# A change to a kernel

A Trainium2 kernel in raw Bass. Each change is traced through the code before it is run; then its result is given, and at the end why.

## The inputs

From the reference program:

~~~python
kernel_name = 'mk_gnn_preln_d2_gnn_r8_c8a63d'
~~~

The reference program's inputs, by name, type and shape:

~~~text
x: float32 [12500, 128]
src: int32 [400000]
dst: int32 [400000]
edge_type_8: int32 [400000]
edge_weight: float32 [400000]
L0_gnn_W1: float32 [257, 128]
L0_gnn_b1: float32 [128]
L0_gnn_W2: float32 [128, 128]
L0_gnn_b2: float32 [128]
L0_gnn_U1: float32 [256, 128]
L0_gnn_c1: float32 [128]
L0_gnn_U2: float32 [128, 128]
L0_gnn_c2: float32 [128]
L1_gnn_weight: float32 [4, 128, 128]
L1_gnn_w_comp: float32 [8, 4]
L1_gnn_root_weight: float32 [128, 128]
L1_gnn_bias: float32 [128]
~~~

## The kernel

This version passes the check below. Parts that the changes do not touch are left out, as marked.

~~~python
import concourse.bass as bass
from concourse import mybir
from contextlib import ExitStack
P = 128
GT = 4
GE = GT * P
GPI = 8
TPI = GT * GPI
PPI = GPI // 2
TURN = 2 * GPI
BATCH = 4
AHEAD = 12
HOT = 2
LOGW = 6
W = 1 << LOGW
GPL = 16
LEAD = 4
PPL = GPL // 2
QUAD = 2
BANKS = 4
OCT = 4
BEHIND = 11
def after(eng, sem, n):
    if not (isinstance(n, int) and n <= 0):
        eng.wait_ge(sem, n)
def there(k):
    return not (isinstance(k, int) and k < 0)
def gnn(nc, x, dst, first, last, src_cols, dst_cols, next_cols, type_cols, w, W1, b1, W2, b2, U1, c1, U2, c2,
        basis, comp_t, root, bias, out, n_real):
    fp32, bf16, i32 = mybir.dt.float32, mybir.dt.bfloat16, mybir.dt.int32
    ALU, ACT, AX = mybir.AluOpType, mybir.ActivationFunctionType, mybir.AxisListType
    NP, D = x.shape
    NT = NP // P
    ET = src_cols.shape[1]
    EP = ET * P
    ITERS = ET // TPI
    NGRP = ITERS * GPI
    NPAIR = NGRP // 2
    NB, _, _ = basis.shape
    NR = comp_t.shape[1]
    CH = 7
    NCH = NT // CH
    CW = CH * P
    CA = 4 * P
    MP = 112
    MG = NGRP // MP
    HALF = 2 * GE
    EPS = 1e-5
    LOW = 3.0e38
    FAR = 2.0 ** 20
    assert NT % (2 * CH) == 0 and 7 * MG * GE // 2 <= NP and NGRP % MP == 0 and D == P and ITERS >= 3 and NCH >= 8
    p_tab = nc.dram_tensor("p_tab", (NP, D), fp32).ap()
    q_tab = nc.dram_tensor("q_tab", (NP + W, D), fp32).ap()
    h2_tab = nc.dram_tensor("h2_tab", (NP, D), fp32).ap()
    marks = nc.dram_tensor("marks", (2, EP), bf16).ap()
    relc_tab = nc.dram_tensor("relc_tab", (P, ET), bf16).ap()
    p_rows = p_tab.rearrange("(t p) d -> p t d", p=P)
    q_rows = q_tab[0:NP, :].rearrange("(t p) d -> p t d", p=P)
    h2_rows = h2_tab.rearrange("(t p) d -> p t d", p=P)
    x_rows = x.rearrange("(t p) d -> p t d", p=P)
    out_rows = out.rearrange("(t p) d -> p t d", p=P)
    ctx = ExitStack()
    def sem(name):
        return ctx.enter_context(nc.semaphore(name))
    def tensors(stack, tag=""):
        def sb(name, shape, dt):
            return stack.enter_context(nc.sbuf_tensor(name + tag, shape, dt))
        def ps(name, shape):
            return stack.enter_context(nc.psum_tensor(name + tag, shape, fp32))
        return sb, ps
    def row(v):
        return v.rearrange("(a n) -> a n", a=1)
    def col(v):
        return v.rearrange("(n a) -> n a", a=1)
    def flat(v):
        return v.rearrange("p a d -> p (a d)")
    def pairs(eng, step, lead=1):
        for i in range(lead):
            for u in range(2):
                step(i, u)
        with eng.Fori(lead, NCH // 2 - 1) as i:
            for u in range(2):
                step(i, u)
        for u in range(2):
            step(NCH // 2 - 1, u)
    def sweep(eng, step):
        for s in range(TURN):
            step(0, s)
        with eng.Fori(1, NGRP // TURN - 1) as i:
            for s in range(TURN):
                step(i, s)
        for s in range(TURN):
            step(NGRP // TURN - 1, s)
    def marks_memory(work):
        n = MG * GE
        dI, pI = work[:, 0:n + 1].bitcast(i32), work[:, n:2 * n].bitcast(i32)
        b16 = work[:, 2 * n:2 * n + 3 * n // 2].bitcast(bf16)
        return dI, pI, b16[:, 0:n], b16[:, n:2 * n], b16[:, 2 * n:3 * n]
    def marks_sync(sp, m, base_b):
        dI, pI, cont, lowm, relb = m
        rows = dst[0:EP].rearrange("(p e) -> p e", p=MP)
        sp.dma_start(dI[0:MP, 1:MG * GE + 1], dst[1:EP + 1].rearrange("(p e) -> p e", p=MP)).then_inc(dst_loaded, 16)
        sp.dma_start(dI[0:MP, 0:1], rows[:, 0:1], allow_slow_non_contiguous=True).then_inc(prev_loaded, 16)
        sp.dma_start(base_b[:, :], first.partition_broadcast(P)).then_inc(base_loaded, 16)
    def marks_sync_store(sp, m, wide=False):
        dI, pI, cont, lowm, relb = m
        sp.wait_ge(mark_step, 4 if wide else 3)
        sp.dma_start(marks[0, :].rearrange("(p e) -> p e", p=MP), relb[0:MP, :]).then_inc(marks_stored, 16)
        sp.dma_start(marks[1, :].rearrange("(p e) -> p e", p=MP), lowm[0:MP, :]).then_inc(marks_stored, 16)
    def marks_sync_cols(sp, m):
        dI, pI, cont, lowm, relb = m
        sp.dma_start(dI[:, 0:ET], dst_cols).then_inc(cols_loaded, 16)
        sp.dma_start(pI[:, 0:ET], next_cols).then_inc(next_loaded, 16)
    def marks_sync_end(sp, relc):
        sp.wait_ge(cols_step, 2)
        sp.dma_start(relc_tab, relc).then_inc(relc_stored, 16)
        sp.wait_ge(marks_stored, 32)
        sp.wait_ge(relc_stored, 16)
    def marks_vector(dve, m, wide=False):
        dL = m[0][0:MP, :]
        cont, lowm, relb = (v[0:MP, :] for v in m[2:5])
        dI, pI = dL[:, 1:MG * GE + 1], dL[:, 0:MG * GE]
        g3 = lambda v: v.rearrange("p (g e) -> p g e", e=GE)
        base = g3(dI)[:, :, 0:1].to_broadcast([MP, MG, GE])
        dve.wait_ge(dst_loaded, 16)
        dve.wait_ge(prev_loaded, 16)
        nc.vector.tensor_tensor(cont, dI, pI, ALU.is_equal).then_inc(mark_step, 1)
        dve.wait_ge(mark_step, 1)
        nc.vector.tensor_scalar(lowm, cont, -1.0, LOW, ALU.add, ALU.mult).then_inc(mark_step, 1)
        dve.wait_ge(shift_set, 1)
        nc.vector.scalar_tensor_tensor(out=g3(relb), in0=g3(dI), scalar=shift[0:MP, 0:1], in1=base,
                                       op0=ALU.add, op1=ALU.subtract).then_inc(mark_step, 1)
        if wide:
            dve.wait_ge(mark_step, 2)
            last = g3(dI)[:, :, GE - 1:GE].to_broadcast([MP, MG, GE])
            nc.vector.tensor_tensor(g3(cont), g3(dI), last, ALU.not_equal).then_inc(wide_step, 1)
            dve.wait_ge(wide_step, 1)
            nc.vector.tensor_scalar(cont, cont, FAR, W - 0.5, ALU.mult, ALU.add).then_inc(wide_step, 1)
            dve.wait_ge(wide_step, 2)
            dve.wait_ge(mark_step, 3)
            nc.vector.tensor_tensor(relb, relb, cont, ALU.min).then_inc(mark_step, 1)
    def marks_vector_places(dve, m, base_b, relc):
        dcol, ncol = m[0][:, 0:ET], m[1][:, 0:ET]
        islast = m[2][:, 0:ET]
        g3 = lambda v: v.rearrange("p (g t) -> p g t", t=GT)
        dve.wait_ge(cols_loaded, 16)
        dve.wait_ge(next_loaded, 16)
        dve.wait_ge(base_loaded, 16)
        nc.vector.tensor_tensor(islast, dcol, ncol, ALU.not_equal).then_inc(cols_step, 1)
        nc.vector.scalar_tensor_tensor(out=g3(relc), in0=g3(dcol), scalar=shift[:, 0:1],
                                       in1=base_b[:, :].unsqueeze(2).to_broadcast([P, NGRP, GT]),
                                       op0=ALU.add, op1=ALU.subtract).then_inc(cols_step, 1)
    def marks_vector_lasts(dve, m, relc, relL):
        dve.wait_ge(cols_step, 2)
        nc.vector.scalar_tensor_tensor(out=relL[:, :], in0=relc, scalar=1.0, in1=m[2][:, 0:ET],
                                       op0=ALU.add, op1=ALU.mult).then_inc(cols_step, 1)
        dve.wait_ge(cols_step, 3)
        nc.vector.tensor_scalar(relL[:, :], relL[:, :], -1.0, None, ALU.add).then_inc(cols_step, 1)
        dve.wait_ge(cols_step, 4)
    with ctx:
        keep, _ = tensors(ctx)
        aggT = keep("aggT", [P, NP + W], fp32)
        ident = keep("ident", [P, P], fp32)
        idx0 = keep("idx0", [P, ET], i32)
        win = keep("win", [1, NGRP], i32)
        lane = keep("lane", [P, W], fp32)
        pidx = keep("pidx", [P, 1], fp32)
        shift = keep("shift", [P, 1], fp32)
        npass = keep("npass", [1, 1], i32)
        work = aggT
        dst_loaded = sem("dst_loaded")
        prev_loaded = sem("prev_loaded")
        base_loaded = sem("base_loaded")
        cols_loaded = sem("cols_loaded")
        next_loaded = sem("next_loaded")
        mark_step = sem("mark_step")
        cols_step = sem("cols_step")
        marks_stored = sem("marks_stored")
        relc_stored = sem("relc_stored")
        shift_set = sem("shift_set")
        wide_step = sem("wide_step")
        mark_sems = [dst_loaded, prev_loaded, base_loaded, cols_loaded, next_loaded, mark_step, cols_step,
                     marks_stored, relc_stored, shift_set, wide_step]
        hT = keep("hT", [P, NT * P], fp32)
        estack = ctx.enter_context(ExitStack())
        ekeep, _ = tensors(estack)
        relL = ekeep("relL", [P, ET], bf16)
        with ExitStack() as ph:
            sb, ps = tensors(ph)
            FIRST = 6
            xa = sb("xa0", [P, NT, D], fp32)
            w1a = sb("w1a", [P, D], fp32)
            stat = sb("stat", [P, 2, CH, 6], fp32)
            mv = sb("mv", [P, 2, CH, 2], fp32)
            std = sb("std", [P, 2, CH], fp32)
            rstd = sb("rstd", [P, 2, CH], fp32)
            nmr = sb("nmr", [P, 2, CH], fp32)
            epsc = sb("epsc", [P, 1], fp32)
            hn = sb("hn", [P, 2, CH, D], fp32)
            pr = sb("pr", [P, 2, CW], fp32)
            psH = ps("psH", [P, 2, 1024])
            psP = ps("psP0", [P, 2, 1024])
            x_loaded = [sem(f"x_loaded{n}") for n in range(NCH)]
            w1_loaded = sem("w1_loaded")
            idx_loaded = sem("idx_loaded")
            win_loaded = sem("win_loaded")
            ident_zeroed = sem("ident_zeroed")
            ident_ready = sem("ident_ready")
            eps_ready = sem("eps_ready")
            stats_done = sem("stats_done")
            moments_done = sem("moments_done")
            std_done = sem("std_done")
            rstd_done = sem("rstd_done")
            scaled = sem("scaled")
            normed = sem("normed")
            h_transposed = sem("h_transposed")
            h_kept = sem("h_kept")
            p_done = sem("p_done")
            p_copied = sem("p_copied")
            p_stored = [sem(f"p_stored{n}") for n in range(2)]
            with nc.Block() as block:
                @block.sync
                def _(sp):
                    def load(k):
                        sp.dma_start(xa[:, k * CH:(k + 1) * CH, :], x_rows[:, k * CH:(k + 1) * CH, :]).then_inc(x_loaded[k], 16)
                    load(0)
                    sp.dma_start(w1a[:, :], W1[0:D, :]).then_inc(w1_loaded, 16)
                    for k in range(1, FIRST):
                        load(k)
                    sp.dma_start(win[:, :], row(first)).then_inc(win_loaded, 16)
                    for k in range(NCH):
                        if k + FIRST < NCH:
                            load(k + FIRST)
                        if k + FIRST == NCH:
                            sp.dma_start(idx0[:, :], src_cols).then_inc(idx_loaded, 16)
                        sp.wait_ge(p_copied, k + 1)
                        sp.dma_start(p_rows[:, k * CH:(k + 1) * CH, :],
                                     pr[:, k % 2, :].rearrange("p (t d) -> p t d", t=CH)).then_inc(p_stored[k % 2], 16)
                    sp.wait_ge(idx_loaded, 16)
                    sp.wait_ge(win_loaded, 16)
                    for u in range(2):
                        sp.wait_ge(p_stored[u], 16 * (NCH // 2))
                @block.gpsimd
                def _(pool):
                    pool.memset(ident[:, :], 0.0).then_inc(ident_zeroed, 1)
                    pool.wait_ge(ident_zeroed, 1)
                    pool.affine_select(out=ident[:, :], in_=ident[:, :], compare_op=ALU.not_equal, fill=1.0,
                                       base=0, pattern=[[-1, P]], channel_multiplier=1).then_inc(ident_ready, 1)
                    pool.iota(lane[:, :], pattern=[[1, W]], base=0, channel_multiplier=0,
                              allow_small_or_imprecise_dtypes=True)
                    pool.iota(pidx[:, :], pattern=[[0, 1]], base=0, channel_multiplier=1,
                              allow_small_or_imprecise_dtypes=True)
                    pool.memset(shift[:, :], 0.0).then_inc(shift_set, 1)
                @block.scalar
                def _(act):
                    act.wait_ge(eps_ready, 1)
                    def deviation(k):
                        act.wait_ge(moments_done, k + 1)
                        nc.scalar.activation(std[:, k % 2, :], mv[:, k % 2, :, 1], ACT.Sqrt, bias=epsc[:, 0:1], scale=1.0).then_inc(std_done, 1)
                    def norm(k):
                        act.wait_ge(scaled, k + 1)
                        if k >= 2:
                            act.wait_ge(h_transposed, k - 1)
                        for t in range(CH):
                            ins = nc.scalar.activation(hn[:, k % 2, t, :], xa[:, k * CH + t, :], ACT.Relu,
                                                       bias=nmr[:, k % 2, t:t + 1], scale=rstd[:, k % 2, t:t + 1])
                        ins.then_inc(normed, 1)
                    def keep(k):
                        act.wait_ge(h_transposed, k + 1)
                        nc.scalar.activation(hT[:, k * CW:(k + 1) * CW], psH[:, k % 2, 0:CW], ACT.Copy).then_inc(h_kept, 1)
                    deviation(0)
                    for k in range(NCH):
                        if k + 1 < NCH:
                            deviation(k + 1)
                        norm(k)
                        if k >= 1:
                            keep(k - 1)
                    keep(NCH - 1)
                @block.tensor
                def _(pe):
                    pe.wait_ge(ident_ready, 1)
                    pe.wait_ge(w1_loaded, 16)
                    def turn(k):
                        pe.wait_ge(normed, k + 1)
                        if k >= 2:
                            pe.wait_ge(h_kept, k - 1)
                        for t in range(CH):
                            ins = nc.tensor.transpose(psH[:, k % 2, t * P:(t + 1) * P], hn[:, k % 2, t, :], ident[:, :])
                        ins.then_inc(h_transposed, 1)
                    def project(k):
                        pe.wait_ge(h_kept, k + 1)
                        if k >= 2:
                            pe.wait_ge(p_copied, k - 1)
                        for t in range(CH):
                            a = k * CW + t * P
                            ins = nc.tensor.matmul(psP[:, k % 2, t * P:(t + 1) * P], hT[:, a:a + P], w1a[:, :], start=True, stop=True)
                        ins.then_inc(p_done, 1)
                    for k in range(NCH):
                        turn(k)
                        if k >= 1:
                            project(k - 1)
                    project(NCH - 1)
                @block.vector
                def _(dve):
                    nc.vector.memset(epsc[:, :], EPS).then_inc(eps_ready, 1)
                    def moments(k):
                        dve.wait_ge(x_loaded[k], 16)
                        for t in range(CH):
                            ins = nc.vector.bn_stats(stat[:, k % 2, t, :], xa[:, k * CH + t, :])
                        ins.then_inc(stats_done, 1)
                        dve.wait_ge(stats_done, k + 1)
                        for t in range(CH):
                            ins = nc.vector.bn_aggr(mv[:, k % 2, t, :], stat[:, k % 2, t, :])
                        ins.then_inc(moments_done, 1)
                    def scale(k):
                        dve.wait_ge(std_done, k + 1)
                        if k >= 2:
                            dve.wait_ge(normed, k - 1)
                        nc.vector.reciprocal(rstd[:, k % 2, :], std[:, k % 2, :]).then_inc(rstd_done, 1)
                        dve.wait_ge(rstd_done, k + 1)
                        dve.wait_ge(moments_done, k + 1)
                        nc.vector.scalar_tensor_tensor(out=nmr[:, k % 2, :], in0=mv[:, k % 2, :, 0], scalar=-1.0, in1=rstd[:, k % 2, :],
                                                       op0=ALU.mult, op1=ALU.mult).then_inc(scaled, 1)
                    def copy(k):
                        dve.wait_ge(p_done, k + 1)
                        if k >= 2:
                            dve.wait_ge(p_stored[k % 2], 16 * (k // 2))
                        nc.vector.tensor_copy(pr[:, k % 2, :], psP[:, k % 2, 0:CW]).then_inc(p_copied, 1)
                    moments(0)
                    moments(1)
                    for k in range(NCH):
                        scale(k)
                        if k >= 2:
                            copy(k - 2)
                        if k + 2 < NCH:
                            moments(k + 2)
                    copy(NCH - 2)
                    copy(NCH - 1)
        consts_loaded = sem("consts_loaded")
        w1c_loaded = sem("w1c_loaded")
        agg_zeroed = sem("agg_zeroed")
        idx_ready = sem("idx_ready")
        gathered = [sem(f"gathered{n}") for n in range(GPI)]
        places_loaded = [sem(f"places_loaded{n}") for n in range(GPI // 2)]
        masks_loaded = [sem(f"masks_loaded{n}") for n in range(GPI // 2)]
        rows_loaded = [sem(f"rows_loaded{n}") for n in range(GPI // 2)]
        onehot_ready = sem("onehot_ready")
        z_done = sem("z_done")
        relu_done = sem("relu_done")
        msg_done = sem("msg_done")
        scanned = sem("scanned")
        back_done = sem("back_done")
        picks_ready = sem("picks_ready")
        picked = sem("picked")
        added = sem("added")
        tail_loaded = sem("tail_loaded")
        place_ready = sem("place_ready")
        w1b_loaded = sem("w1b_loaded")
        pad_zeroed = sem("pad_zeroed")
        pad_stored = sem("pad_stored")
        lasts_loaded = sem("lasts_loaded")
        q_done = sem("q_done")
        q_copied = sem("q_copied")
        q_stored = [sem(f"q_stored{n}") for n in range(2)]
        pass_step = sem("pass_step")
        edge_sems = [tail_loaded, place_ready, consts_loaded, w1c_loaded, agg_zeroed, idx_ready, *gathered, *rows_loaded, *places_loaded,
                     *masks_loaded, onehot_ready, z_done, relu_done, msg_done, scanned, back_done,
                     picks_ready, picked, added]
        def clear(sems):
            with nc.Block() as block:
                @block.gpsimd
                def _(pool):
                    pool.dma_reset()
                    for s in sems:
                        pool.sem_clear(s)
        def max_edges(tag, again, wide=False):
            WQ = W + wide
            with ExitStack() as ph:
                sb, ps = tensors(ph, tag)
                G = sb("G", [P, GPI, GT, D], fp32)
                Qw = sb("Qw", [WQ + 1, GPI, D], fp32)
                oh = sb("oh", [WQ + 1, GPI, GE], fp32)
                Z = sb("Z", [P, 2, GE], fp32)
                R = sb("R", [P, 2, GE], fp32)
                O = sb("O", [P, 2, GE], fp32)
                E = sb("E", [P, 2, GT, W], fp32)
                pl = sb("pl", [WQ, GPI // 2, HALF], bf16)
                mk = sb("mk", [P, GPI // 2, HALF], bf16)
                idxs = sb("idxs", [P, TURN, GT], i32)
                assert NGRP % TURN == 0
                w2 = sb("w2", [P, D], fp32)
                b1c = sb("b1c", [P, 1], fp32)
                b2b = sb("b2b", [P, D], fp32)
                place = sb("place", [P, 1], fp32)
                if wide:
                    tail = sb("tail", [1, NGRP], i32)
                psZ = ps("psZ", [P, 2, GE])
                psM = ps("psM", [P, 2, GE])
                psB = ps("psB", [P, 2, GE])
                psE = ps("psE", [P, 2, GE])
                opening = not again and not wide
                if opening:
                    w1b = sb("w1b", [P, D], fp32)
                    zrow = sb("zrow", [W, D], fp32)
                    relc = sb("relc", [P, ET], bf16)
                    base_b = sb("base_b", [P, NGRP], i32)
                    ends = sb("ends", [1, NGRP], i32)
                    m = marks_memory(work[:, :])
                    qrow = [flat(Z[:, :, :])[:, 0:CW], flat(O[:, :, :])[:, 0:CW]]
                    psQ = [flat(psM[:, :, :]), flat(psB[:, :, :])]
                with nc.Block() as block:
                    @block.sync
                    def _(sp):
                        if opening:
                            sp.dma_start(w1b[:, :], W1[D:2 * D, :]).then_inc(w1b_loaded, 16)
                            marks_sync(sp, m, base_b)
                            sp.dma_start(ends[:, :], row(last)).then_inc(lasts_loaded, 16)
                            marks_sync_store(sp, m)
                            marks_sync_cols(sp, m)
                            sp.wait_ge(pad_zeroed, 1)
                            sp.dma_start(q_tab[NP:NP + W, :], zrow[:, :]).then_inc(pad_stored, 16)
                        for s in range(GPI):
                            sp.dma_start(Qw[WQ:WQ + 1, s, :], W1[2 * D:2 * D + 1, :]).then_inc(w1c_loaded, 16)
                        sp.dma_start(w2[:, :], W2).then_inc(consts_loaded, 16)
                        sp.dma_start(b1c[:, :], col(b1)).then_inc(consts_loaded, 16)
                        sp.dma_start(b2b[:, :], b2.partition_broadcast(P)).then_inc(consts_loaded, 16)
                        if wide:
                            sp.dma_start(tail[:, :], row(last)).then_inc(tail_loaded, 16)
                            sp.wait_ge(tail_loaded, 16)
                        if opening:
                            for u in range(2):
                                sp.wait_ge(q_stored[u], 16 * (NCH // 2))
                            sp.wait_ge(pad_stored, 16)
                            sp.wait_ge(marks_stored, 32)
                        def step(i, s):
                            k, r = TURN * i + s, s % GPI
                            if there(k - GPI):
                                sp.wait_ge(z_done, k - GPI + 1 + (s % 2 == 0))
                            sp.nop(nofuse=True)
                            r0 = sp.value_load(win[0:1, bass.ds(k, 1)], min_val=0, max_val=NP)
                            sp.dma_start(Qw[0:W, r, :], q_tab[bass.ds(r0, W), :]).then_inc(rows_loaded[r // 2], 16)
                            if wide:
                                r1 = sp.value_load(tail[0:1, bass.ds(k, 1)], min_val=0, max_val=NP)
                                sp.dma_start(Qw[W:WQ, r, :], q_tab[bass.ds(r1, 1), :]).then_inc(rows_loaded[r // 2], 16)
                            if s % 2 == 0:
                                h = r // 2
                                sp.dma_start(oh[WQ:WQ + 1, r:r + 2, :].rearrange("p a e -> p (a e)"),
                                             row(w)[:, bass.ds(k * GE, HALF)]).then_inc(rows_loaded[h], 16)
                                if there(k - GPI):
                                    sp.wait_ge(scanned, k - GPI + 3)
                                    sp.nop(nofuse=True)
                                sp.dma_start(pl[:, h, :], marks[0, bass.ds(k * GE, HALF)].partition_broadcast(WQ)
                                             ).then_inc(places_loaded[h], 16)
                                sp.dma_start(mk[:, h, :], marks[1, bass.ds(k * GE, HALF)].partition_broadcast(P)
                                             ).then_inc(masks_loaded[h], 16)
                        sweep(sp, step)
                        if opening:
                            marks_sync_end(sp, relc[:, :])
                    @block.gpsimd
                    def _(pool):
                        if opening:
                            pool.memset(zrow[:, :], 0.0).then_inc(pad_zeroed, 1)
                        def step(i, s):
                            k, r = TURN * i + s, s % GPI
                            if s % BATCH == 0:
                                pool.wait_ge(idx_ready, TURN // BATCH * i + s // BATCH + 1)
                                pool.nop(nofuse=True)
                            if there(k - GPI):
                                pool.wait_ge(z_done, k - GPI + 1)
                                pool.nop(nofuse=True)
                            for j in range(GT):
                                pool.indirect_dma_start(G[:, r, j, :], None, p_tab,
                                                        bass.IndirectOffsetOnAxis(ap=idxs[:, s, j:j + 1], axis=0)
                                                        ).then_inc(gathered[r], 16)
                        sweep(pool, step)
                    @block.tensor
                    def _(pe):
                        if opening:
                            pe.wait_ge(w1b_loaded, 16)
                            for k in range(NCH):
                                if k >= 2:
                                    pe.wait_ge(q_copied, k - 1)
                                for t in range(CH):
                                    a = k * CW + t * P
                                    ins = nc.tensor.matmul(psQ[k % 2][:, t * P:(t + 1) * P], hT[:, a:a + P], w1b[:, :],
                                                           start=True, stop=True)
                                ins.then_inc(q_done, 1)
                        pe.wait_ge(consts_loaded, 48)
                        pe.wait_ge(w1c_loaded, 16 * GPI)
                        def z(i, s):
                            k, b, r = TURN * i + s, s % 2, s % GPI
                            n = TURN // GPI * i + s // GPI
                            pe.wait_ge(gathered[r], 16 * GT * (n + 1))
# ... lines 494 to 531 left out
                    def _(act):
                        if opening:
                            for k in range(NCH):
                                act.wait_ge(q_done, k + 1)
                                if k >= 2:
                                    act.wait_ge(q_stored[k % 2], 16 * (k // 2))
                                nc.scalar.activation(qrow[k % 2], psQ[k % 2][:, 0:CW], ACT.Copy).then_inc(q_copied, 1)
                                act.wait_ge(q_copied, k + 1)
                                act.dma_start(q_rows[:, k * CH:(k + 1) * CH, :],
                                              qrow[k % 2].rearrange("p (t d) -> p t d", t=CH)).then_inc(q_stored[k % 2], 16)
                            for u in range(2):
                                act.wait_ge(q_stored[u], 16 * (NCH // 2))
                        act.wait_ge(consts_loaded, 48)
                        def step(i, s):
                            k, b = TURN * i + s, s % 2
                            act.wait_ge(z_done, k + 1)
                            if there(k - 2):
                                act.wait_ge(msg_done, k - 1)
                            nc.scalar.activation(Z[:, b, :], psZ[:, b, :], ACT.Relu, bias=b1c[:, 0:1]).then_inc(relu_done, 1)
                        sweep(act, step)
                    @block.vector
                    def _(dve):
# ... lines 554 to 578 left out
                        def picks(k, b):
                            dve.wait_ge(back_done, k + 1)
                            if there(k - 2):
                                dve.wait_ge(picked, k - 1)
                            nc.vector.tensor_tensor(O[:, b, :].rearrange("p (j d) -> p j d", j=GT),
                                                    psB[:, b, :].rearrange("p (j d) -> p j d", j=GT),
                                                    b2b[:, :].unsqueeze(1).to_broadcast([P, GT, D]), ALU.add)
                            nc.vector.tensor_tensor(E[:, b, :, :], lane[:, :].unsqueeze(1).to_broadcast([P, GT, W]),
                                                    relL[:, bass.ds(k * GT, GT)].unsqueeze(2).to_broadcast([P, GT, W]),
                                                    ALU.is_equal).then_inc(picks_ready, 1)
                        def add(k, b):
                            dve.wait_ge(picked, k + 1)
                            after(dve, added, k)
                            dve.nop(nofuse=True)
                            r0 = dve.value_load(win[0:1, bass.ds(k, 1)], min_val=0, max_val=NP)
                            to = aggT[:, bass.ds(r0, W)]
                            nc.vector.tensor_tensor(to, psE[:, b, 0:W], to, ALU.add).then_inc(added, 1)
                        for s in range(0, AHEAD, BATCH):
                            indices(0, s)
                        if opening:
                            marks_vector(dve, m)
                            marks_vector_places(dve, m, base_b, relc[:, :])
                            marks_vector_lasts(dve, m, relc[:, :], relL)
                            dve.wait_ge(marks_stored, 32)
                            dve.wait_ge(lasts_loaded, 16)
                            nc.vector.tensor_tensor(ends[:, :], ends[:, :], win[:, :], ALU.subtract).then_inc(pass_step, 1)
                            dve.wait_ge(pass_step, 1)
                            nc.vector.tensor_reduce(npass[0:1, 0:1], ends[:, :], AX.X, ALU.max).then_inc(pass_step, 1)
                            dve.wait_ge(pass_step, 2)
                            nc.vector.tensor_scalar(npass[0:1, 0:1], npass[0:1, 0:1], LOGW, None, ALU.logical_shift_right).then_inc(pass_step, 1)
                            dve.wait_ge(pass_step, 3)
                            nc.vector.tensor_scalar(npass[0:1, 0:1], npass[0:1, 0:1], 1.0, None, ALU.add).then_inc(pass_step, 1)
                            dve.wait_ge(pass_step, 4)
                        if not again:
                            nc.vector.memset(aggT[:, 0:NP + W], 0.0).then_inc(agg_zeroed, 1)
                        dve.wait_ge(place_ready, 1)
                        for s in range(HOT):
                            onehot(0, s)
                        dve.wait_ge(consts_loaded, 48)
                        if not again:
                            dve.wait_ge(agg_zeroed, 1)
                        def step(i, s):
                            k = TURN * i + s
                            if not (isinstance(k, int) and k + HOT >= NGRP):
                                onehot(i + (s + HOT) // TURN, (s + HOT) % TURN)
                            if s % BATCH == 0 and not (isinstance(k, int) and k + AHEAD >= NGRP):
                                indices(i + (s + AHEAD) // TURN, (s + AHEAD) % TURN)
                            if there(k - 1):
                                scan(i - (s == 0), (s + TURN - 1) % TURN)
                            if there(k - 2):
                                picks(k - 2, s % 2)
                            if there(k - 3):
                                add(k - 3, (s + 1) % 2)
                        sweep(dve, step)
                        scan(NGRP // TURN - 1, TURN - 1)
                        picks(NGRP - 2, 0)
                        add(NGRP - 3, 1)
                        picks(NGRP - 1, 1)
                        add(NGRP - 2, 0)
                        add(NGRP - 1, 1)
        win_moved = sem("win_moved")
        def move_windows(tag, relL=None, wide=False):
            with ExitStack() as ph:
                sb, _ = tensors(ph, tag)
                if relL is None:
                    spare = hT
                    relL = sb("relLm", [P, ET], bf16)
                else:
                    spare = sb("spare", [P, 7 * MG * GE // 2], fp32)
                relc = sb("relcm", [P, ET], bf16)
                base_b = sb("basem", [P, NGRP], i32)
                m = marks_memory(spare[:, :])
                with nc.Block() as block:
                    @block.sync
                    def _(sp):
                        marks_sync(sp, m, base_b)
                        marks_sync_store(sp, m, wide)
                        marks_sync_cols(sp, m)
                        marks_sync_end(sp, relc[:, :])
                    @block.vector
                    def _(dve):
                        step = 0 if wide else W
                        nc.vector.tensor_scalar(win[0:1, :], win[0:1, :], float(step), float(NP), ALU.add, ALU.min).then_inc(win_moved, 1)
                        nc.vector.tensor_scalar(shift[:, :], shift[:, :], -float(step), None, ALU.add).then_inc(shift_set, 1)
                        marks_vector(dve, m, wide)
                        marks_vector_places(dve, m, base_b, relc[:, :])
                        marks_vector_lasts(dve, m, relc[:, :], relL)
        def enter():
            for eng in (nc.sync, nc.gpsimd, nc.tensor, nc.scalar, nc.vector):
                eng.nop(nofuse=True)
        def passes():
            return nc.values_load(npass[0:1, 0:1], min_val=1, max_val=NP // W + 1)
        max_edges("", False)
        more = passes()
        with nc.If(more > 1):
            enter()
            clear(mark_sems + edge_sems)
            move_windows("_w", relL, True)
            max_edges("_w", False, True)
            with nc.Fori(1, more):
                clear(mark_sems + edge_sems)
                move_windows("_a", relL)
                max_edges("_a", True)
        nc.end_ifs()
        estack.close()
        xkeep, _ = tensors(ctx)
        xa = xkeep("xa", [P, NT, D], fp32)
        with ExitStack() as ph:
            sb, ps = tensors(ph)
            u1 = sb("u1", [P, 2, D], fp32)
            u2 = sb("u2", [P, D], fp32)
            rootw = sb("rootw", [P, D], fp32)
            c1c = sb("c1c", [P, 1], fp32)
            biasc = sb("biasc", [P, 1], fp32)
            c2b = sb("c2b", [P, D], fp32)
            epsd = sb("epsd", [P, 1], fp32)
            y1 = sb("y1", [P, CW], fp32)
            hn2 = sb("hn2", [P, 2, CH, D], fp32)
            hs2 = sb("hs2", [P, CW], fp32)
            hr2 = sb("hr2", [P, 2, CW], fp32)
            sq2 = sb("sq2", [P, CW], fp32)
            xsum2 = sb("xsum2", [P, CH], fp32)
            xvar2 = sb("xvar2", [P, CH], fp32)
            std2 = sb("std2", [P, CH], fp32)
            rs2 = sb("rs2", [P, CH], fp32)
            psA = ps("psA", [P, 1024])
            psY = ps("psY", [P, 1024])
            psX = ps("psX", [P, 1024])
            psR = ps("psR", [P, 1024])
            x_first = sem("x_first")
            x_again = sem("x_again")
            wts_loaded = sem("wts_loaded")
            epsd_ready = sem("epsd_ready")
            y1_done = sem("y1_done")
            y1_relu = sem("y1_relu")
            y2_done = sem("y2_done")
            x1_added = sem("x1_added")
            x1_done = sem("x1_done")
            xsum2_done = sem("xsum2_done")
            centered2 = sem("centered2")
            squared2 = sem("squared2")
            xvar2_done = sem("xvar2_done")
            std2_done = sem("std2_done")
            rs2_done = sem("rs2_done")
            normed2 = sem("normed2")
            h2_rowed = sem("h2_rowed")
            h2_stored = [sem(f"h2_stored{n}") for n in range(2)]
            h2_transposed = sem("h2_transposed")
            h2_relu = sem("h2_relu")
            root_done = sem("root_done")
            root_kept = sem("root_kept")
            loads = [(u1[:, 0, :], U1[0:D, :]), (u1[:, 1, :], U1[D:2 * D, :]), (u2[:, :], U2), (rootw[:, :], root),
                     (c1c[:, :], col(c1)), (biasc[:, :], col(bias)), (c2b[:, :], c2.partition_broadcast(P))]
            with nc.Block() as block:
                @block.sync
                def _(sp):
                    for to, frm in loads:
                        sp.dma_start(to, frm).then_inc(wts_loaded, 16)
                    sp.dma_start(xa[:, 0:2 * CH, :], x_rows[:, 0:2 * CH, :]).then_inc(x_first, 16)
                    sp.dma_start(xa[:, 2 * CH:NT, :], x_rows[:, 2 * CH:NT, :]).then_inc(x_again, 16)
                    def step(i, u):
                        k = 2 * i + u
                        sp.wait_ge(h2_rowed, k + 1)
                        sp.dma_start(h2_rows[:, bass.ds(k * CH, CH), :],
                                     hr2[:, u, :].rearrange("p (t d) -> p t d", t=CH)).then_inc(h2_stored[u], 16)
                    pairs(sp, step)
                    for u in range(2):
                        sp.wait_ge(h2_stored[u], 16 * (NCH // 2))
# ... lines 747 to 834 left out
                def _(dve):
                    nc.vector.memset(epsd[:, :], EPS).then_inc(epsd_ready, 1)
                    nc.vector.memset(aggT[:, NP:NP + W], 0.0)
                    dve.wait_ge(wts_loaded, 16 * len(loads))
                    dve.wait_ge(x_first, 16)
                    def update(k, u):
                        xc = xa[:, bass.ds(k * CH, CH), :]
                        dve.wait_ge(y2_done, k + 1)
                        nc.vector.tensor_tensor(xc, psX[:, 0:CW].rearrange("p (t d) -> p t d", t=CH), xc, ALU.add).then_inc(x1_added, 1)
                        dve.wait_ge(x1_added, k + 1)
                        nc.vector.tensor_tensor(xc, xc, c2b[:, :].unsqueeze(1).to_broadcast([P, CH, D]), ALU.add).then_inc(x1_done, 1)
                        dve.wait_ge(x1_done, k + 1)
                        dve.nop(nofuse=True)
                        nc.vector.tensor_reduce(xsum2[:, :], xc, AX.X, ALU.add).then_inc(xsum2_done, 1)
                        dve.wait_ge(xsum2_done, k + 1)
                        if there(k - 2):
                            dve.wait_ge(h2_transposed, k - 1)
                            dve.wait_ge(h2_rowed, k - 1)
                        nc.vector.scalar_tensor_tensor(out=hn2[:, u, :, :], in0=xsum2[:, :].unsqueeze(2).to_broadcast([P, CH, D]),
                                                       scalar=-1.0 / D, in1=xc, op0=ALU.mult, op1=ALU.add).then_inc(centered2, 1)
                    def scale(k, u):
                        dve.wait_ge(std2_done, k + 1)
                        nc.vector.reciprocal(rs2[:, :], std2[:, :]).then_inc(rs2_done, 1)
                        dve.wait_ge(rs2_done, k + 1)
                        nc.vector.tensor_tensor(hn2[:, u, :, :], hn2[:, u, :, :], rs2[:, :].unsqueeze(2).to_broadcast([P, CH, D]),
                                                ALU.mult).then_inc(normed2, 1)
                    def variance(k):
                        dve.wait_ge(squared2, k + 1)
                        nc.vector.tensor_reduce(xvar2[:, :], sq2[:, :].rearrange("p (t d) -> p t d", t=CH), AX.X,
                                                ALU.add).then_inc(xvar2_done, 1)
                    def step(i, u):
                        k = 2 * i + u
                        update(k, u)
                        if there(k - 1):
                            scale(k - 1, 1 - u)
                        variance(k)
                        if isinstance(k, int) and k == 1:
                            dve.wait_ge(x_again, 16)
                    pairs(dve, step)
                    scale(NCH - 1, 1)
# ... lines 875 to 889 left out
        def sum_edges(tag):
            with ExitStack() as ph:
                sb, ps = tensors(ph, tag)
                L1I = NGRP // GPL
                GN, SN = GPL * GT * D, 2 * 2 * GT * NB * W
                NOCT = NPAIR // OCT
                assert NGRP % GPL == 0 and L1I >= 3 and GN + SN <= NT * P
                G = hT[:, 0:GN].rearrange("p (s j d) -> p s j d", s=GPL, j=GT)
                S = [hT[:, GN:GN + SN].rearrange("p (c t b w) -> p c t b w", c=2, t=2 * GT, b=NB),
                     sb("S", [P, 2, 2 * GT, NB, W], fp32)]
# ... lines 900 to 910 left out
                V = sb("V", [P, NB, D], fp32)
# ... lines 912 to 916 left out
                A = sb("A", [P, 2, NB, OCT, 2 * W], fp32)
# ... lines 918 to 927 left out
                with nc.Block() as block:
                    @block.sync
                    def _(sp):
                        sp.dma_start(V[:, :, :], basis.rearrange("b i o -> i b o")).then_inc(l1_consts, 16)
                        for b in range(NB):
                            sp.dma_start(compb[:, b, :], comp_t[b, :].partition_broadcast(P)).then_inc(l1_consts, 16)
                        def step(i, q):
                            if q % OCT == 0:
                                c, n = q // OCT, 2 * i + q // OCT
                                if there(n - 2):
                                    sp.wait_ge(hot_ready, OCT * (n - 2) + OCT)
                                    sp.nop(nofuse=True)
                                sp.dma_start(typ[:, c, :], type_cols[:, bass.ds(n * TPI, TPI)]).then_inc(kinds_loaded[c], 16)
                                sp.dma_start(relc[:, c, :], relc_tab[:, bass.ds(n * TPI, TPI)]).then_inc(kinds_loaded[c], 16)
                        rounds(sp, step)
                    @block.gpsimd
                    def _(pool):
                        pool.iota(rel_no[:, :], pattern=[[1, NR]], base=0, channel_multiplier=0,
                                  allow_small_or_imprecise_dtypes=True).then_inc(l1_iota, 1)
                        def step(i, q):
                            p = PPL * i + q
                            if q % QUAD == 0:
                                pool.wait_ge(l1_idx_ready, (PPL // QUAD) * i + q // QUAD + 1)
                                pool.nop(nofuse=True)
                            if there(p - PPL):
                                pool.wait_ge(pair_done, p - PPL + 1)
                                pool.nop(nofuse=True)
                            for s in range(2 * q, 2 * q + 2):
                                for j in range(GT):
                                    pool.indirect_dma_start(G[:, s, j, :], None, h2_tab,
                                                            bass.IndirectOffsetOnAxis(ap=idxs[:, s, j:j + 1], axis=0)
                                                            ).then_inc(l1_gathered[q], 16)
                        rounds(pool, step)
                    @block.tensor
                    def _(pe):
                        pe.wait_ge(l1_consts, 16 * (NB + 1))
                        def sums(i, q):
                            p, b = PPL * i + q, q % BANKS
                            if there(p - BANKS):
                                pe.wait_ge(sums_copied, p - BANKS + 1)
                            pe.wait_ge(sel_ready, p + 1)
                            pe.wait_ge(l1_gathered[q], 16 * 2 * GT * (i + 1))
                            for u in range(2):
                                for j in range(GT):
                                    ins = nc.tensor.matmul(psA[:, b, u * NB * W:(u + 1) * NB * W], G[:, 2 * q + u, j, :],
                                                           S[q // 2 % 2][:, q % 2, u * GT + j, :, :].rearrange("p b w -> p (b w)"),
                                                           start=u + j == 0, stop=u * GT + j == 2 * GT - 1)
                            return ins
                        def bases(c):
                            for n in range(NB):
                                ins = nc.tensor.matmul(psV[:, c, :], V[:, n, :], A[:, c, n, :, :].rearrange("p o w -> p (o w)"),
                                                       start=n == 0, stop=n == NB - 1)
                            return ins
                        def step(i, q):
                            p = PPL * i + q
                            ins = sums(i, q)
                            if q % OCT == OCT - 1 and there(p - 2 * OCT + 1):
                                ins = bases((q // OCT + 1) % 2)
                            ins.then_inc(pair_done, 1)
                        rounds(pe, step)
                        pe.wait_ge(sums_copied, NPAIR)
                        pe.wait_ge(l1_added, 2 * OCT * (NOCT - 2))
                        bases((NOCT - 1) % 2).then_inc(pair_done, 1)
                    @block.scalar
                    def _(act):
                        def step(i, q):
                            p = PPL * i + q
                            act.wait_ge(pair_done, p + 1)
                            nc.scalar.activation(A[:, q // OCT, :, q % OCT, :].rearrange("p b (u w) -> p b u w", u=2),
                                                 psA[:, q % BANKS, :].rearrange("p (u b w) -> p b u w", u=2, b=NB),
                                                 ACT.Copy).then_inc(sums_copied, 1)
                        rounds(act, step)
# ... lines 1000 to 1075 left out
        with nc.If(more > 1):
            enter()
            clear(mark_sems)
            with nc.Block() as block:
                @block.sync
                def _(sp):
                    sp.dma_start(win[:, :], row(first)).then_inc(win_reset, 16)
                @block.vector
                def _(dve):
                    dve.wait_ge(win_reset, 16)
                    nc.vector.tensor_scalar(win[0:1, :], win[0:1, :], -float(W), None, ALU.add).then_inc(win_moved, 1)
                    nc.vector.memset(shift[:, :], float(W)).then_inc(win_moved, 1)
# ... lines 1088 to 1108 left out
                def _(act):
                    def step(i, u):
                        k = 2 * i + u
                        if there(k - 2):
                            act.wait_ge(ra_transposed, k - 1)
                        nc.scalar.activation(ra[:, u, :], aggT[:, bass.ds(k * CW, CW)], ACT.Relu).then_inc(ra_done, 1)
                    pairs(act, step)
                @block.tensor
                def _(pe):
                    def step(i, u):
                        k = 2 * i + u
                        pe.wait_ge(ra_done, k + 1)
                        if there(k - 2):
                            pe.wait_ge(x2_done, k - 1)
                        for t in range(CH):
                            ins = nc.tensor.transpose(psT[:, u, t * P:(t + 1) * P], ra[:, u, t * P:(t + 1) * P], ident[:, :])
                        ins.then_inc(ra_transposed, 1)
                    pairs(pe, step)
                @block.vector
                def _(dve):
                    def step(i, u):
                        k = 2 * i + u
                        dve.wait_ge(ra_transposed, k + 1)
                        xc = xa[:, bass.ds(k * CH, CH), :]
                        nc.vector.tensor_tensor(xc, psT[:, u, 0:CW].rearrange("p (t d) -> p t d", t=CH), xc, ALU.add).then_inc(x2_done, 1)
                    pairs(dve, step)
                @block.sync
                def _(sp):
                    def step(i, u):
                        k = 2 * i + u
                        sp.wait_ge(x2_done, k + 1)
                        sp.dma_start(out_rows[:, bass.ds(k * CH, CH), :], xa[:, bass.ds(k * CH, CH), :]).then_inc(out_stored, 16)
                    pairs(sp, step)
                    sp.wait_ge(out_stored, 16 * NCH)
_INS = ['x', 'dst', 'first', 'last', 'src_cols', 'dst_cols', 'next_cols', 'type_cols', 'w', 'W1', 'b1', 'W2', 'b2', 'U1', 'c1',
        'U2', 'c2', 'basis', 'comp_t', 'root', 'bias']
def kernel(x, src, dst, edge_type_8, edge_weight, L0_gnn_W1, L0_gnn_b1, L0_gnn_W2, L0_gnn_b2, L0_gnn_U1, L0_gnn_c1,
# ... lines 1146 to 1155 left out
    def columns(v):
        return np.ascontiguousarray(v.reshape(-1, P).T)
    def padded(v, fill):
        return np.pad(v, (0, e_pad - e), constant_values=fill)
    dst_pad = padded(dst, n)
    ins = {
        'x': np.pad(x, ((0, n_pad - n), (0, 0))), 'dst': np.pad(dst_pad, (1, 0), constant_values=-1),
        'first': dst_pad[::GE], 'last': dst_pad[GE - 1::GE], 'src_cols': columns(padded(src, 0)), 'dst_cols': columns(dst_pad),
        'next_cols': columns(np.pad(dst_pad, (0, 1), constant_values=-1)[1:]), 'type_cols': columns(padded(kind, 0)),
        'w': padded(w, 0),
        'W1': L0_gnn_W1, 'b1': L0_gnn_b1, 'W2': L0_gnn_W2, 'b2': L0_gnn_b2, 'U1': L0_gnn_U1, 'c1': L0_gnn_c1,
# ... lines 1167 to 1170 left out
    for name in _INS:
        a = np.ascontiguousarray(ins[name])
        arrays[f"in_{name}"] = a
        args.append(nc.dram_tensor(f"in_{name}", a.shape, mybir.dt.from_np(a.dtype), kind="ExternalInput").ap())
    args.append(nc.dram_tensor("out_x", (n_pad, d), mybir.dt.float32, kind="ExternalOutput").ap())
# ... lines 1176 to 1179 left out
~~~

## The check

Each version is built for the chip and then run in the instruction-level simulator with its race detector on. The run must end, and the outputs must be finite and agree with the reference within bounds. A version can fail by a data race, a semaphore race, a deadlock, NaN or inf, wrong values, a read of memory that it has not written, or a refusal by the build. The simulator fills memory that was never written with NaN and refuses most reads of bytes that still belong to an earlier tile. The race detector takes semaphore waits and drains, with what follows from them, as order. Queue order serves between TensorE's matmuls and transposes, except in the row-tile case below; on another engine it does not order a compute instruction's write after an earlier compute instruction's read, whatever the distance. It also counts as data races, when nothing orders them, two engines on one PSUM bank and 32-partition quadrant, reads included; two matmuls from different row tiles of one tiling mode into one bank and quadrant; and two Pool instructions in which different Q7 cores both read or both write the same 16 partitions, the cores being counted from each operand's start partition. A wait on an engine's compute instruction covers its earlier compute instructions. Most reads of SBUF or PSUM bytes last written under another tensor's name are refused, padding included.

## Change 1, to the kernel above

~~~diff
--- before.py
+++ after.py
@@ -96,21 +96,25 @@
         dI, pI = work[:, 0:n + 1].bitcast(i32), work[:, n:2 * n].bitcast(i32)
         b16 = work[:, 2 * n:2 * n + 3 * n // 2].bitcast(bf16)
         return dI, pI, b16[:, 0:n], b16[:, n:2 * n], b16[:, 2 * n:3 * n]
-    def marks_sync(sp, m, base_b):
+    def marks_sync_rows(sp, m):
         dI, pI, cont, lowm, relb = m
         rows = dst[0:EP].rearrange("(p e) -> p e", p=MP)
         sp.dma_start(dI[0:MP, 1:MG * GE + 1], dst[1:EP + 1].rearrange("(p e) -> p e", p=MP)).then_inc(dst_loaded, 16)
         sp.dma_start(dI[0:MP, 0:1], rows[:, 0:1], allow_slow_non_contiguous=True).then_inc(prev_loaded, 16)
+    def marks_sync(sp, m, base_b):
+        marks_sync_rows(sp, m)
         sp.dma_start(base_b[:, :], first.partition_broadcast(P)).then_inc(base_loaded, 16)
     def marks_sync_store(sp, m, wide=False):
         dI, pI, cont, lowm, relb = m
         sp.wait_ge(mark_step, 4 if wide else 3)
         sp.dma_start(marks[0, :].rearrange("(p e) -> p e", p=MP), relb[0:MP, :]).then_inc(marks_stored, 16)
         sp.dma_start(marks[1, :].rearrange("(p e) -> p e", p=MP), lowm[0:MP, :]).then_inc(marks_stored, 16)
+    def marks_sync_next(sp, m):
+        dI, pI, cont, lowm, relb = m
+        sp.dma_start(pI[:, 0:ET], next_cols).then_inc(next_loaded, 16)
     def marks_sync_cols(sp, m):
         dI, pI, cont, lowm, relb = m
         sp.dma_start(dI[:, 0:ET], dst_cols).then_inc(cols_loaded, 16)
-        sp.dma_start(pI[:, 0:ET], next_cols).then_inc(next_loaded, 16)
     def marks_sync_end(sp, relc):
         sp.wait_ge(cols_step, 2)
         sp.dma_start(relc_tab, relc).then_inc(relc_stored, 16)
@@ -233,6 +237,8 @@
                             load(k + FIRST)
                         if k + FIRST == NCH:
                             sp.dma_start(idx0[:, :], src_cols).then_inc(idx_loaded, 16)
+                            marks_sync_rows(sp, marks_memory(work[:, :]))
+                            marks_sync_next(sp, marks_memory(work[:, :]))
                         sp.wait_ge(p_copied, k + 1)
                         sp.dma_start(p_rows[:, k * CH:(k + 1) * CH, :],
                                      pr[:, k % 2, :].rearrange("p (t d) -> p t d", t=CH)).then_inc(p_stored[k % 2], 16)
@@ -330,10 +336,10 @@
                     moments(1)
                     for k in range(NCH):
                         scale(k)
+                        if k + 2 < NCH:
+                            moments(k + 2)
                         if k >= 2:
                             copy(k - 2)
-                        if k + 2 < NCH:
-                            moments(k + 2)
                     copy(NCH - 2)
                     copy(NCH - 1)
         consts_loaded = sem("consts_loaded")
@@ -413,7 +419,7 @@
                     def _(sp):
                         if opening:
                             sp.dma_start(w1b[:, :], W1[D:2 * D, :]).then_inc(w1b_loaded, 16)
-                            marks_sync(sp, m, base_b)
+                            sp.dma_start(base_b[:, :], first.partition_broadcast(P)).then_inc(base_loaded, 16)
                             sp.dma_start(ends[:, :], row(last)).then_inc(lasts_loaded, 16)
                             marks_sync_store(sp, m)
                             marks_sync_cols(sp, m)
@@ -653,6 +659,7 @@
                     def _(sp):
                         marks_sync(sp, m, base_b)
                         marks_sync_store(sp, m, wide)
+                        marks_sync_next(sp, m)
                         marks_sync_cols(sp, m)
                         marks_sync_end(sp, relc[:, :])
                     @block.vector
~~~

### Trace

1. The diff, hunk by hunk.
 - `marks_sync` is split: `marks_sync_rows` does the two `dst` loads (`dst_loaded`, `prev_loaded`), and `base_b` stays in `marks_sync`.
 - `marks_sync_next` takes the `next_cols` load into `pI[:, 0:ET]` (`next_loaded`); `marks_sync_cols` keeps only `dst_cols`.
 - First phase, sync queue: at `k + FIRST == NCH` both new helpers run on `marks_memory(work[:, :])`, that is `aggT`.
 - First phase, vector: `moments(k + 2)` moves ahead of `copy(k - 2)`.
 - Opening of `max_edges`: `marks_sync` shrinks to the `base_b` load.
 - `move_windows`: `marks_sync_next` is called after `marks_sync_store`.

2. Who owns `aggT` in the first phase? It is allocated by `keep` before that phase and stays open. Apart from the new loads, the printed first-phase streams write `xa`, `hT`, `hn`, `pr`, `idx0`, `p_tab`, the PSUM tensors and small tensors, none of which is `aggT`. Loading into it early therefore meets no other user there. The name is the same in the next block, so ownership holds.

3. Where do the early loads land? With n = MG*GE, `dI` is `work[:, 0:n + 1]` and `pI` is `work[:, n:2 * n]`, both 4-byte views. `dI` has n + 1 columns, so its last column, n, is column 0 of `pI`.
 - `dI[0:MP, 1:MG * GE + 1]` writes work columns 1 to n on partitions 0 to 111.
 - `dI[0:MP, 0:1]` writes column 0 only.
 - `pI[:, 0:ET]` writes columns n to n + ET - 1 on partitions 0 to 127.
 The first and third both write column n on partitions 0 to 111: one 4-byte word on each of 112 partitions.

4. Does anything order those two writes? In the old code, `next_cols` was issued in `marks_sync_cols`, after `marks_sync_store` had done `sp.wait_ge(mark_step, 3)`. That wait followed the vector reads of `dI`, themselves behind `dve.wait_ge(dst_loaded, 16)`. Now the sync queue issues the `dst` load, the `prev` load and the `next_cols` load with no wait between. The Trainium skill's DMA page says two DMAs on the same queue are not ordered; only a completion semaphore orders them. No wait on `dst_loaded` precedes the third issue. The two writes of column n are unordered.

5. Does a later wait separate the new write from the readers? `marks_vector` waits for `dst_loaded` and `prev_loaded`, then reads `dI = dL[:, 1:MG * GE + 1]`, which includes column n. It does not wait for `next_loaded`; that wait is in `marks_vector_places`, later. The end of the first-phase sync stream waits on `idx_loaded`, `win_loaded` and `p_stored`, not on the semaphores of these loads. Thus no wait on its own semaphore stands between the `next_cols` write and that read. Even a fixed landing order would spoil one use: either the last edge mark of a row or the `next_cols` entry for column 0.

6. Remaining `dst_cols` load: `dI[:, 0:ET]` covers columns 0 to ET - 1. ET = EP/128 while n = EP/112, so ET < n and it misses `pI`. It still follows `mark_step` 3. This place is sound.

7. Can the vector reorder deadlock or race? Trip k = 0: `scale(0)`, `moments(2)`. `x_loaded[2]` comes from the first six loads. Middle trip k = 4: `moments(6)` needs `load(6)`, issued in sync trip 0 before any `p_copied` wait. Trip k = 5 needs `load(7)`, issued in sync trip 1 after `p_copied` 1, and `copy(0)` ran in trip 2. The last calls, `copy(NCH - 2)` and `copy(NCH - 1)`, are unchanged. `mv` slot k % 2 is rewritten by `bn_aggr` after `stats_done` k + 3, which covers the earlier vector reads in `scale(k)`; ScalarE's read is covered by `std_done` k + 1. `bn_stats` into `stat` follows the `moments_done` wait in `scale(k)`. No fault here.

8. In `move_windows`, does the moved load have its guard? `marks_sync_next` follows `marks_sync_store`, whose wait is 3 or 4 on `mark_step`, so the `dI` reads behind the third step are finished. In the wide form, step 4 depends on the `last` comparison as well. That path keeps its order.

9. Weighing: the overlap at column n is on the unconditional first-phase path and is met on every schedule, before any output could be compared. Wrong values may follow, but the unordered write pair comes first. The forecast is a data race between the `dst` load and the `next_cols` load in `aggT`.

Verdict before the run: it fails with a data race (chance of passing: 4 in 100).

### Result

The version failed with a data race.

~~~text
RaceCondition: Single-core race (core 0)
WRITE(aggT) without proper synchronization with prior op WRITE(aggT) that updates dst_loaded to 16, but this WRITE only waited on dst_loaded >= 0. Both are SDMA packets (numbered per (queue, engine) ring, over the whole run, in the order their producers registered them): prior is packets on HWDGE queue of SP (qSPDynamicHW) engines 0,1,2,3,4,5,6,7,8,9,10,11,12,13,14,15 (#25 on engine 0); current is packets on HWDGE queue of SP (qSPDynamicHW) engines 0,1,2,3,4,5,6,7,8,9,10,11,12,13,14,15 (#27 on engine 0): the two DMAs spray these bytes over their engines differently (or the simulator does not k [cut]
Prior Instruction I-85 :  SP DMACopy out=[dt.int32@aggT_set+1:[[12608, 112], [1, 3584]]] in=[dt.int32@in_dst_set+1:[[3584, 112], [1, 3584]]] queue=qSPDynamicHW mode=Copy oob_is_err=True cce_op=AluOpType.bypass single_packet=False ant_dge_precooked=True  update:S[dst_loaded]+=16
Current Instruction I-87 :  SP DMACopy out=[dt.int32@aggT_set+3584:[[12608, 128], [1, 3136]]] in=[dt.int32@in_next_cols_set:[[3136, 128], [1, 3136]]] queue=qSPDynamicHW mode=Copy oob_is_err=True cce_op=AluOpType.bypass single_packet=False ant_dge_precooked=True  update:S[next_loaded]+=16
~~~

## Trying a fix

Step 3 found it: I-85 writes `aggT` columns 1 to 3584 and I-87 starts at 3584. The current write waited for `dst_loaded` >= 0, not 16. As step 5 shows, with the loads kept early the memory must be separate; `pI` starting one column later supplies that for every caller.

~~~diff
--- before.py
+++ after.py
@@ -94,5 +94,5 @@
     def marks_memory(work):
         n = MG * GE
-        dI, pI = work[:, 0:n + 1].bitcast(i32), work[:, n:2 * n].bitcast(i32)
+        dI, pI = work[:, 0:n + 1].bitcast(i32), work[:, n + 1:2 * n].bitcast(i32)
         b16 = work[:, 2 * n:2 * n + 3 * n // 2].bitcast(bf16)
         return dI, pI, b16[:, 0:n], b16[:, n:2 * n], b16[:, 2 * n:3 * n]
~~~

`next_cols` now fills columns 3585 to 6720, past `dI` and below the 16-bit marks at 7168. The shortened view holds 3583 columns and needs 3136, so no total grows. Its reader still waits for `next_loaded`. The `dst` loads touch disjoint columns and their reader waits for both. The remaining risk is loads left in flight across the first block's end, or a fault in left-out lines; a pass is likely. Chance of passing: 90 in 100.

The patched version passed the check.

The pass confirms that the check finds no race or wrong value left with `pI` one column later; it was not run on a chip. This cures the fault: the loads stay early, no wait is added and the `moments` order stays. Only one spare column of `pI` is given up. `move_windows` takes the same layout, so its views are disjoint too. No run tested the reorder or the `move_windows` hunk alone.

## Why change 1 failed

The deciding rule is on the Trainium skill's DMA page: DMAs on one queue are not ordered by it, and a dependent one needs a wait for the earlier one's completion semaphore. In the passing kernel `sp.wait_ge(mark_step, 3)` held the `next_cols` load until the Vector reads of `dI` were done.

A chip is exposed too: whichever write lands last, one consumer of the shared column can get the other's integer, either the last `dst` entry of a row or the first `next_cols` entry (not run).

The trace in hindsight. The forecast was right, by the right cause. Steps 3 and 4 decided it and hold: the shared column, and no wait between the issues. Recounted, ET = 3136 is below n = 3584, so step 6 holds. In step 7 `load(7)` does follow only `p_copied` 1, from `copy(0)` in trip 2. The pass of the patched version, which keeps the reordered `moments` and the early loads, supports both for this checker. Step 5 named a second fault, the shared column, where even a fixed landing order would spoil one use; the patched version no longer has it, since the columns are disjoint.

To carry over. When a DMA load is moved ahead of a semaphore wait, compute the exact column ranges of every view carved from the same tensor, since any overlap, even of one column, that only that wait had serialised becomes an unordered write against another write or a read, here a double write.
